# A change to a kernel

A Trainium2 kernel in raw Bass. Each change is traced through the code before it is run; then its result is given, and at the end why.

## The kernel

This version passes the check below. Parts that the changes do not touch are left out, as marked.

~~~python
from contextlib import ExitStack
import numpy as np
import concourse.bass as bass
from concourse import mybir
ALU = mybir.AluOpType
ACT = mybir.ActivationFunctionType
F32 = mybir.dt.float32
F32R = mybir.dt.float32r
BF16 = mybir.dt.bfloat16
F16 = mybir.dt.float16
I32 = mybir.dt.int32
I16 = mybir.dt.int16
# ... lines 13 to 15 left out
N, D, E = 1250, 512, 20000
NE, TOPK = 8, 1250 // 8
TT = 125
NT = N // TT
C = D // 128
ET = 125
NE_T = E // ET
W = 17
# ... lines 24 to 32 left out
WARM, WARMER = 12, 8
CHUNKS = [(0, 416), (416, 832), (832, N)]
PARTS = [(0, 1), (1, 2), (2, 3), (3, 5), (5, 8), (8, NT)]
ON_ACT = (4, 6, 7, 9)
ON_DVE = (0, 1, 2, 3, 5, 8)
LN_EPS, CLIP_EPS, SINKHORN = 1e-5, 1e-6, 8
SLOT = 128
REST = 32
# ... lines 41 to 46 stand in the diff
WAYS = 2 ** RADIX
LANES = WAYS - 1
HALF = NT // 2
MASKED = [(0, 6), (6, NT)]
TP = NE_T // 2
EARLY = 2
CUTS = (slice(0, 112), slice(112, TT))
KB = 1024
def psum_plan():
    uses, filled, readers, turn = {}, [0] * 8, [[] for _ in range(8)], {}
    def use(name, banks, *read_by):
        k = turn.get(banks, 0)
        turn[banks] = k + 1
        b = banks[k % len(banks)]
        uses[name] = (b, filled[b] + 1, readers[b])
        filled[b] += 1
        readers[b] = list(read_by)
    low, high = (0, 1, 2, 3), (4, 5, 6, 7)
    def turned(i):
        if i < NT:
# ... lines 67 to 72 stand in the diff
    for c in range(C):
        use(f"mp{c}", (4, 5, 6), ("mph_ready", c + 1), ("mpl_ready", c + 1))
        if c == 0:
            use("kmt", (7,), ("diag_ready", 1))
        if c == 1:
            use("kmb", (7,), ("k_shift", NT))
# ... lines 79 to 101 left out
    for ch in range(3):
        for f in range(C):
            n = ch * C + f + 1
            use(f"z{ch}_{f}", (low, high, low)[ch], ("zh_ready", n), ("zl_ready", n))
    for i in range(NT):
        use(f"h2_{i}", high, ("h2h_ready", i + 1), ("h2l_ready", i + 1))
    for i in range(NT + 1):
        if i < NT:
# ... lines 110 to 116 stand in the diff
        use(f"sink{r}", (3, 0), ("p_ready", r + 2) if r + 1 < SINKHORN else ("ind_ready", 1))
    for r in range(len(SHIFTS)):
        use(f"rad{r}", (1, 2), ("count_read", r + 1))
    use("rank", (4,), ("tie_ready", 1))
    use("order", (5,), ("place_ready", 1))
    use("slots", (6,), ("idx_ready", 1))
    use("gates", (7,), ("gate_ready", 1))
    for j, c in enumerate(COLUMNS):
# ... lines 125 to 132 stand in the diff
    column, n = {}, 0
    for s in range(VISITS[0]):
        column[0, s] = n
# ... lines 136 to 172 left out
def gps_block(nc, x_in, src_t, dst_t, rows_in, gW1T, gb1, gW2T, gb2, WqT, WkT, Wv, mW1, mW2T,
              gate_w, experts, out):
    plan = psum_plan()
    scratch = nc.dram_tensor("scratch", [N, 2 * D], F32).ap()
    with ExitStack() as ctx:
        base = nc.sbuf_base + (-nc.sbuf_base) % 32
        def at(name, shape, dt, off):
            return nc.alloc_sbuf_tensor_at(name, shape, dt, offset=base + int(off * KB))
        areas = {"a": [197 * KB, int(207.8 * KB)], "p": [125 * KB, 135 * KB], "k": [120 * KB, 125 * KB],
                 "c": [int(161.5 * KB), 173 * KB], "m": [int(189.5 * KB), 197 * KB]}
        def small(name, shape, dt, area):
            size = int(np.prod(shape[1:])) * mybir.dt.size(dt)
            off = areas[area][0]
            areas[area][0] += size + (-size) % 32
            assert areas[area][0] <= areas[area][1], (name, areas[area])
            return at(name, shape, dt, off / KB)
# ... lines 189 to 198 left out
        K = at("K", [128, NT, D], F32, 0)
# ... lines 200 to 223 left out
        AC = at("AC", [128, 2, N - CHUNKS[2][0]], F32R, 192.75)
        Y = at("Y", [128, NT, D], F32, 137.25)
        YT = at("YT", [128, 2, C, TT + 3], F32, 157.5)
        YX = at("YX", [128, RING, 2, D], F32, 137.25)
        FTH, FTL = pair("FT", [128, 2, C, SLOT], 125, 4)
        FTR = at("FTR", [128, C, SLOT], F32, 133)
        FO = at("FO", [128, 4, D], F32, 100)
# ... lines 231 to 237 stand in the diff
        below = small("below", [128, NB], F32, "k")
        EDGE = at("EDGE", [128, 2, NE_T], I32, 121)
        KEYS = at("KEYS", [128, 2, NE_T], F32, 117)
# ... lines 241 to 244 left out
        ESUM = small("ESUM", [128, D], F32, "p")
        ident = small("ident", [128, 128], F32, "a")
        ones = small("ones", [128, 128], F32, "a")
        tri = small("tri", [128, 128], F32, "a")
        iota = small("iota", [128, 128], F16, "a")
        places = small("places", [128, HOTW], F16, "a")
# ... lines 251 to 256 stand in the diff
        RING_S = at("RING_S", [128, RING_B, 128], BF16, 125)
        RING_D = at("RING_D", [128, RING_B, W * NT], BF16, 129)
        start = small("start", [128, NB + 1], F32, "a")
# ... lines 260 to 266 left out
        rstd = small("rstd", [128, 4, NT], F32, "a")
        away = small("away", [128, NT], F32, "a")
        rmax = small("rmax", [128, NT], F32, "a")
        rsum = small("rsum", [128, 2, NT], F32, "a")
# ... lines 271 to 279 stand in the diff
        tri16 = small("tri16", [128, 128], BF16, "c")
        lane = small("lane", [128, LANES], I32, "c")
        ctab = small("ctab", [128, len(SHIFTS), LANES], I32, "c")
# ... lines 283 to 286 left out
        before = small("before", [128, NE, NT + 1], BF16, "c")
# ... lines 288 to 303 left out
        gate = small("gate", [128, 3, NT], BF16, "c")
        gres = small("gres", [128, 2, NT], F32, "c")
        gh = small("gh", [128, 3, NT], BF16, "c")
        tokv = small("tokv", [128, 3, NC], F32, "c")
# ... lines 308 to 312 left out
        PLACE = small("PLACE", [128, NC, NT], F16, "m")
        GATE = small("GATE", [128, 3, NC, NT], BF16, "m")
        PS = [ctx.enter_context(nc.psum_tensor(f"ps{b}", [128, 512], F32)) for b in range(8)]
        def view(name, chunks=C):
            return PS[plan[name][0]].rearrange("p (c t) -> p c t", c=chunks)
        full = [sem(f"bank_full{b}") for b in range(8)]
# ... lines 319 to 325 stand in the diff
            "k_stored kmax_step diag_ready rmax_ready q_exp q_ready k_shift k_exp eh_ready el_ready "
            "esum_step krs_ready e_used vph_ready vpl_ready th_ready tl_ready cph_ready "
            "cpl_ready zero_ready keys_ready again_chain marked visited adj_hi q_inv qth_ready qtl_ready mix_added flag_in "
# ... lines 329 to 335 stand in the diff
        again_used = [sem(f"again_used{s}") for s in range(AGAIN)]
        splits = {"wk": (RAW_K, WKH, WKL), "w2": (RAW_2, W2H, W2L), "w1": (RAW_A, W1H, W1L),
                  "wv": (RAW_A, WVH, WVL), "wq": (RAW_A, WQH, WQL), "g1": (RAW_A, G1H, G1L),
                  "g2": (RAW_G2, G2H, G2L)}
# ... lines 340 to 352 left out
        def reads(eng, name):
            eng.wait_ge(full[plan[name][0]], plan[name][1])
# ... lines 355 to 364 left out
        def counts_of(g):
            lo, hi = group(g)
            return PS[4 + g % 2][0:TT, 0:NT * (hi - lo)].rearrange("p (d k) -> p k d", k=NT)
        def column(j):
            return slice(COLUMNS[j], COLUMNS[j] + 1)
        block = ctx.enter_context(nc.Block())
        @block.sync
        def _(sp):
            def rows(w):
                return w.rearrange("(c p) f -> p c f", p=128)
            def tiles(a, i, n=1):
                return a[TT * i:TT * (i + n), :].rearrange("(i p) f -> p i f", p=TT)
            def load_x(part):
                lo, hi = PARTS[part]
                for p in CUTS:
                    sp.dma_start(X[p, lo:hi, :], tiles(x_in, lo, hi - lo)[p]).then_inc(ld_x[part], 16)
            def load_wk(c):
                sp.dma_start(RAW_K[:, c, :], WkT[128 * c:128 * (c + 1), :]).then_inc(ld_wk[c], 16)
            def load_weight(name, w):
                sp.dma_start(splits[name][0][:], rows(w)).then_inc(loads[name], 16)
            load_x(0)
# ... lines 386 to 391 stand in the diff
                load_x(part)
            sp.dma_start(ROWS[0:TP], rows_in).then_inc(loads["edges"], 16)
            load_weight("w2", mW2T)
            load_weight("w1", mW1)
            for last, name, w in (("w1", "wv", Wv), ("wv", "wq", WqT), ("wq", "g1", gW1T)):
                sp.wait_ge(*hi_of(last, C - 1))
                for c in range(C):
                    sp.wait_ge(*lo_of(last, c))
                load_weight(name, w)
                if name == "wq":
                    sp.wait_ge(done["esum_step"], NT)
                    sp.wait_ge(done["eh_ready"], NT)
                    sp.wait_ge(done["el_ready"], NT)
                    for p in CUTS:
                        sp.dma_start(X[p], tiles(x_in, 0, NT)[p]).then_inc(loads["x_again"], 16)
            sp.wait_ge(done["cpl_ready"], C)
            sp.dma_start(bias[0][0:TT, :], gb1.rearrange("(a f) -> a f", a=1).broadcast_to([TT, D])).then_inc(loads["b1"], 16)
            sp.wait_ge(done["mix_added"], NT)
            load_weight("g2", gW2T)
            sp.dma_start(EDGE[0:ET, 0, :], src_t).then_inc(loads["pairs"], 16)
            sp.dma_start(EDGE[0:ET, 1, :], dst_t).then_inc(loads["pairs"], 16)
            sp.dma_start(bias[1][0:TT, :], gb2.rearrange("(a f) -> a f", a=1).broadcast_to([TT, D])).then_inc(loads["b2"], 16)
            def store_x(i):
                sp.wait_ge(done["x_final"], i + 1)
                for p in CUTS:
                    sp.dma_start(tiles(out, i)[p], X[p, i:i + 1, :]).then_inc(done["st_out"], 16)
                    sp.dma_start(tiles(scratch, i)[p, :, D:2 * D], X[p, i:i + 1, :]).then_inc(done["st_scratch"], 16)
            def store_y(i):
                sp.wait_ge(done["y_ready"], i + 1)
                for p in CUTS:
                    sp.dma_start(tiles(scratch, i)[p, :, 0:D], Y[p, i:i + 1, :]).then_inc(done["st_scratch"], 16)
            def load_expert(e):
                sp.dma_start(RAW_E[e][:], rows(experts[e])).then_inc(loads[f"exp{e}"], 16)
            reads(sp, f"h2_{NT - 1}")
            sp.wait_ge(done["h2_biased"], NT)
            sp.wait_ge(done["zl_ready"], 3 * C)
            sp.dma_start(gw[:], rows(gate_w[0])).then_inc(loads["gate"], 16)
# ... lines 429 to 433 left out
            reads(sp, f"o{NT - 1}")
            for e in range(EARLY, NE - 1):
                load_expert(e)
# ... lines 437 to 446 stand in the diff
        def _(pool):
            count = [0]
            def link(ins):
                count[0] += 1
                ins.then_inc(done["pool_chain"], 1)
                pool.wait_ge(done["pool_chain"], count[0])
            link(nc.gpsimd.memset(ones[:], 1.0))
# ... lines 454 to 463 left out
            def split_lo(name, c):
                raw, hi, lo = splits[name]
                pool.wait_ge(*hi_of(name, c))
                nc.gpsimd.tensor_tensor(lo[:, c, :], raw[:, c, :], hi[:, c, :].bitcast(F32),
                                        ALU.subtract).then_inc(done["w_lo_pool"], 1)
            def rest_of_x(i):
                pool.wait_ge(done["xnh_ready"], i + 1)
                nc.gpsimd.tensor_tensor(XNL[0:TT, i, :], XF[0:TT, i, :], XNH[0:TT, i, :].bitcast(F32),
                                        ALU.subtract).then_inc(done["xnl_ready"], 1)
# ... lines 473 to 488 left out
            for s in range(VISITS[1]):
                n = sum(s < x for x in VISITS[1:])
                o = COLUMN[1, s]
                ins = nc.gpsimd.iota(first[:, o:o + n], [[W * NT, n]], base=W * NT, channel_multiplier=0,
# ... lines 493 to 495 left out
            ins.then_inc(done["ranges"], 1)
# ... lines 497 to 510 left out
            pool.wait_ge(done["st_scratch"], 2 * 16 * len(CUTS) * NT)
            pool.wait_ge(done["from_ready"], 1)
            def gather(j):
                nc.gpsimd.indirect_dma_start(
                    out=YX[0:SLOT, j % RING].rearrange("p a f -> p (a f)"), out_offset=None, in_=scratch,
                    in_offset=bass.IndirectOffsetOnAxis(ap=idx[0:SLOT, 0, column(j)].bitcast(U32), axis=0)).then_inc(gathered[j % RING], 16)
            for j in range(RING):
                gather(j)
            pool.wait_ge(done["st_out"], 16 * len(CUTS) * NT)
            for j in range(NC):
                pool.wait_ge(done["fo_ready"], j + 1)
# ... lines 522 to 528 left out
        def _(pe):
            def opens(name):
                for what, value in plan[name][2]:
                    pe.wait_ge(done[what], value)
                return PS[plan[name][0]]
            def closes(name, ins):
                ins.then_inc(full[plan[name][0]], 1)
            def visits(unit, n):
                for v in VISITS_AT.get((unit, n), ()):
# ... lines 538 to 546 left out
                    pe.matmul(PS[4 + g % 2][0:TT, o:o + width(b)], hot_s(v)[:, 0:TT], hot_d(v, width(b)), start=(s == 0),
                              stop=(s == VISITS[b] - 1), skip_group_check=True).then_inc(done["visited"], 1)
            def terms(ps, stationary, moving, first=True, last=True, between=None, at=1, before=None, unit=None, base=0):
                pairs = [(a, b, c) for c in range(C) for a, b in ((0, 0), (0, 1), (1, 0))]
# ... lines 551 to 565 left out
            def rows_of(t):
                return lambda c: t[:, c, :]
# ... lines 568 to 570 left out
            def warm(n):
                for _ in range(n):
                    pe.matmul(PS[plan["k0"][0]][:, 0:500], HOT_D[:, 0:128], HOT_D[:, 500:1000], start=True, stop=True)
            warm(WARM)
            pe.wait_ge(done["consts"], 1)
            def turn_x(i):
                pe.wait_ge(*xf_of(i))
                opens(f"xt{i}")
                ps = view(f"xt{i}")
                for c in range(C):
                    mm = pe.transpose(ps[:, c, 0:TT], XF[0:TT, i, 128 * c:128 * (c + 1)], ident[0:TT, 0:TT])
                closes(f"xt{i}", mm)
# ... lines 583 to 589 stand in the diff
                kw = dict(between=lambda: turn_x(inside[0]), at=inside[1]) if inside else {}
                tile_product(f"k{i}", i, WKH, WKL, before=wk_ready if i == 0 else None, **kw)
                if i >= 2 and i != 3 and i + 2 < NT:
                    turn_x(i + 2)
            def peak_rows():
                pe.wait_ge(done["diag_ready"], 1)
                closes("kmb", pe.matmul(opens("kmb")[0:TT, :], ones[:, 0:TT], diag[:].rearrange("p c f -> p (c f)"),
# ... lines 597 to 600 left out
            for c in range(C):
# ... lines 602 to 605 left out
                product(f"mp{c}", ps[:], (block_of(W1H, c), block_of(W1L, c)), (rows_of(W2H), rows_of(W2L)), before=add_one,
                        between=peak_rows if c == 1 else None, at=8)
# ... lines 608 to 613 left out
            def tile_ranks():
                pe.wait_ge(done["touched"], 1)
                ps = opens("ranks")[0:TP, 0:2 * NB].rearrange("p (h b) -> p h b", h=2)
                for h in range(2):
                    pe.matmul(ps, tri[0:TP, 0:TP], touch[0:TP, h:h + 1, :].broadcast_to([TP, 2, NB]), start=(h == 0), stop=False,
                              skip_group_check=True)
                closes("ranks", pe.matmul(ps[:, 1, :], ident[0:TP, 0:TP], touch[0:TP, 0, :], start=False, stop=True,
                                          skip_group_check=True))
# ... lines 622 to 699 left out
            def count_again():
# ... lines 701 to 704 left out
                def tiles_again(g, n, opening):
                    for a in range(AGAIN):
                        pe.wait_ge(again[a], g * rounds + n + 1)
                        pe.matmul(ps[:, 0:HOTW], HOT_S[0:ET, a, 0:TT], HOT_D[0:ET, HOTW * a:HOTW * (a + 1)],
                                  start=(opening and a == 0), stop=False, skip_group_check=True).then_inc(again_used[a], 1)
                with pe.Fori(0, NG) as g:
# ... lines 711 to 714 left out
                    pe.matmul(ps[:, 0:2], zero[0:1, 0:TT], zero[0:1, 0:2], start=False, stop=True,
                              skip_group_check=True).then_inc(done["again_full"], 1)
# ... lines 717 to 749 left out
            pe.wait_ge(*lo_of("g2", C - 1))
# ... lines 751 to 754 left out
            def turn_y(i):
                pe.wait_ge(done["y_ready"], i + 1)
                opens(f"yt{i}")
                for c in range(C):
                    mm = pe.transpose(view(f"yt{i}")[:, c, 0:TT], Y[0:TT, i, 128 * c:128 * (c + 1)], ident[0:TT, 0:TT])
                closes(f"yt{i}", mm)
            def turn_last():
                i = NT - 1
                pe.wait_ge(done["x_final"], NT)
                opens(f"yt{i}")
# ... lines 765 to 776 stand in the diff
                for c in range(C):
                    mm = pe.matmul(ps, YT[:, i % 2, c, 0:TT], gw[:, c, :], start=(c == 0), stop=(c == C - 1))
                if i == NT - 1:
                    closes("last", mm)
                elif i == NT - 2:
                    closes("logits", mm)
                else:
                    mm.then_inc(done["yt_used"], 1)
            def collect(i):
# ... lines 786 to 795 stand in the diff
                        pe.matmul(ps, AT[0:TT, k, t], h[0:TT, k, :], start=(k == 0 and n == 0), stop=False)
                if i == 0:
                    pe.wait_ge(done["h2l_ready"], NT)
# ... lines 799 to 804 left out
                with pe.Else():
                    pe.nop()
                pe.matmul(ps, AT[0:TT, NT - 1, t], H2H[0:TT, NT - 1, :], start=False, stop=False)
                closes(f"o{i}", pe.matmul(ps, AT[0:TT, NT - 1, t], H2L[0:TT, NT - 1, :], start=False, stop=True))
            def keep_clock(n, bank):
                for _ in range(n):
# ... lines 811 to 835 stand in the diff
                for h, (lo, hi) in enumerate(MASKED):
                    pe.wait_ge(done["ind_ready"], 2 * r + h + 1)
                    for i in range(lo, hi):
                        mm = pe.matmul(ps[0:TT, 0:NE * LANES], ones16[0:TT, 0:TT], MASK[0:TT, i].rearrange("p e c -> p (e c)"),
                                       start=(i == 0), stop=(i == NT - 1))
                closes(f"rad{r}", mm)
# ... lines 842 to 864 left out
            keep_clock(11, plan["fo1"][0])
            def turn_slot(j):
                pe.wait_ge(gathered[j % RING], 16 * (j // RING + 1))
                opens(f"ft{j}")
                for c in range(C):
                    mm = pe.transpose(view(f"ft{j}")[:, c, 0:SLOT], YX[0:SLOT, j % RING, 0, 128 * c:128 * (c + 1)], ident[0:SLOT, 0:SLOT])
# ... lines 871 to 901 stand in the diff
                return nc.scalar.activation(o, i, ACT.Copy, **kw)
            def split_hi(name, c):
                if name == "wk":
                    act.wait_ge(ld_wk[c], 16)
                else:
                    act.wait_ge(loads[name], 16)
                copy(splits[name][1][:, c, :], splits[name][0][:, c, :]).then_inc(done["w_hi"], 1)
            def ps_of(name):
                return PS[plan[name][0]]
            def root(p):
                w = slice(*PARTS[p])
                act.wait_ge(done["var_ready"], p + 1)
                nc.scalar.activation(rstd[0:TT, 1, w], mv[0:TT, w, 1], ACT.Abs_reciprocal_sqrt, bias=eps[0:TT, 0:1]).then_inc(done["sqrt_ready"], 1)
            def round_x(i):
                act.wait_ge(*xf_of(i))
                copy(XNH[0:TT, i, :], XF[0:TT, i, :]).then_inc(done["xnh_ready"], 1)
            def turned_x(i):
                reads(act, f"xt{i}")
                copy(XTH[:, i, :, 0:TT], view(f"xt{i}")[:, :, 0:TT]).then_inc(done["xth_ready"], 1)
            act.wait_ge(done["eps_ready"], 1)
            nc.scalar.activation(eps[0:TT, 1:2], eps[0:TT, 0:1], ACT.Abs_reciprocal_sqrt)
            def normalise_on_act(i):
                part = next(p for p, (lo, hi) in enumerate(PARTS) if lo <= i < hi)
                act.wait_ge(done["inv_ready"], part + 1)
                nc.scalar.activation(XF[0:TT, i, :], X[0:TT, i, :], ACT.Identity, bias=away[0:TT, i:i + 1],
                                     scale=rstd[0:TT, 2, i:i + 1]).then_inc(done["xf_act"], 1)
            def store_k(i):
                reads(act, f"k{i}")
                copy(K[0:TT, i, :], ps_of(f"k{i}")[0:TT, :]).then_inc(done["k_stored"], 1)
# ... lines 931 to 1002 left out
            for c in range(C):
                reads(act, f"tt{c}")
                copy(TH[:, c, :], ps_of(f"tt{c}")[:]).then_inc(done["th_ready"], 1)
# ... lines 1006 to 1012 left out
            def store_counts(g, v):
                assert g == stored[0]
                stored[0] += 1
                lo, hi = group(g)
                act.wait_ge(done["visited"], v + 1)
                nc.scalar.activation(AT[0:TT, :, lo:hi], counts_of(g), ACT.Copy).then_inc(done["adj_hi"], 1)
            for c in range(C):
                groups_ending(f"vp{c}")
                reads(act, f"vp{c}")
                copy(VPH[:, c, :], ps_of(f"vp{c}")[:]).then_inc(done["vph_ready"], 1)
                split_hi("wq", c)
            def round_q(i):
# ... lines 1025 to 1027 left out
                copy(QTH[:, i % 2, :, 0:TT], view(f"qt{i}")[:, :, 0:TT]).then_inc(done["qth_ready"], 1)
            act.wait_ge(done["krs_ready"], 1)
            for c in range(C):
                groups_ending(f"cp{c}")
                reads(act, f"cp{c}")
                copy(CPH[:, c, :], ps_of(f"cp{c}")[:], scale=krs[:, 1, c:c + 1]).then_inc(done["cph_ready"], 1)
            for i in range(NT):
# ... lines 1035 to 1045 left out
                copy(Q[0:TT, i % 3, :], Q[0:TT, i % 3, :], scale=rsum[0:TT, 1, i:i + 1]).then_inc(done["q_ready"], 1)
# ... lines 1047 to 1053 left out
            for i in range(NT):
                act.wait_ge(done["h1_biased"], i + 1)
                copy(H1H[0:TT, i, :], ps_of(f"h{i}")[0:TT, :]).then_inc(done["h1h_ready"], 1)
# ... lines 1057 to 1059 left out
            for ch, (c0, c1) in enumerate(CHUNKS):
                for f in range(C):
                    reads(act, f"z{ch}_{f}")
                    nc.scalar.activation(ZH[:, f, c0:c1], ps_of(f"z{ch}_{f}")[:, 0:c1 - c0], ACT.Relu).then_inc(done["zh_ready"], 1)
            for i in range(NT):
                act.wait_ge(done["h2_biased"], i + 1)
                copy(H2H[0:TT, i, :], ps_of(f"h2_{i}")[0:TT, :]).then_inc(done["h2h_ready"], 1)
            def copy_yt(i):
                reads(act, f"yt{i}")
                if i >= 2:
                    act.wait_ge(done["yt_used"], i - 1)
                copy(YT[:, i % 2, :, 0:TT], view(f"yt{i}")[:, :, 0:TT]).then_inc(done["yt_ready"], 1)
            def split_expert(e):
                act.wait_ge(loads[f"exp{e}"], 16)
                copy(WEH[e][:], RAW_E[e][:]).then_inc(done["exp_hi"], 1)
# ... lines 1075 to 1085 stand in the diff
            for j, e in enumerate(COLUMNS):
                reads(act, f"ft{j}")
# ... lines 1088 to 1094 stand in the diff
                    copy(FTH[:, e % 2], view(f"ft{j}")).then_inc(done["fth_ready"], 1)
        @block.vector
        def _(dve):
            V = nc.vector
            count = [0]
            def link(ins):
                count[0] += 1
                ins.then_inc(done["dve_chain"], 1)
                dve.wait_ge(done["dve_chain"], count[0])
            def after(name, value):
                dve.wait_ge(done[name], value)
            def ps_of(name):
                return PS[plan[name][0]]
            t = slice(0, TT)
            def inverse_root(i, signal):
# ... lines 1110 to 1112 left out
                V.tensor_scalar(r, v, 1.5, g, ALU.add, ALU.mult).then_inc(done[signal], 1)
            def inverse_roots(w, signal):
# ... lines 1115 to 1118 left out
                V.scalar_tensor_tensor(away[t, w], mv[t, w, 0], -1.0, r, ALU.mult, ALU.mult).then_inc(done[signal], 1)
            def statistics(i):
                for p, (lo, _) in enumerate(PARTS):
                    if lo == i:
                        dve.wait_ge(ld_x[p], 16 * len(CUTS))
                return V.bn_stats(stat[0:TT, i, :], X[0:TT, i, :])
            def moments(p, ins):
                link(ins)
                for i in range(*PARTS[p]):
                    ins = V.bn_aggr(mv[0:TT, i, :], stat[0:TT, i, :])
                ins.then_inc(done["var_ready"], 1)
            def normalise(p):
# ... lines 1131 to 1136 left out
                for i in range(*PARTS[p]):
                    if i in ON_DVE:
                        V.tensor_scalar(XF[0:TT, i, :], X[0:TT, i, :], mv[0:TT, i, 0:1], rstd[0:TT, 2, i:i + 1],
                                        ALU.subtract, ALU.mult).then_inc(done["xf_dve"], 1)
            def x_left(i):
                after("xth_ready", i + 1)
                V.tensor_tensor(XTL[:, i, :, 0:TT], view(f"xt{i}")[:, :, 0:TT], XTH[:, i, :, 0:TT].bitcast(F32),
                                ALU.subtract).then_inc(done["xtl_ready"], 1)
            def split_lo(name, c):
                raw, hi, lo = splits[name]
                dve.wait_ge(*hi_of(name, c))
                V.tensor_tensor(lo[:, c, :], raw[:, c, :], hi[:, c, :].bitcast(F32), ALU.subtract).then_inc(done["w_lo_dve"], 1)
# ... lines 1149 to 1159 left out
            def edges_of_tiles():
                dve.wait_ge(loads["edges"], 16)
# ... lines 1162 to 1164 left out
            normalise(0)
            split_lo("wk", 0)
            moments(1, statistics(1))
# ... lines 1168 to 1173 stand in the diff
            statistics(3)
            moments(3, statistics(4))
            x_left(2)
# ... lines 1177 to 1210 left out
            def row_keys():
                src, dst = ROWS[0:TP, 0], ROWS[0:TP, 1]
                a, part = edge[0:TP, 0], edge[0:TP, 1]
                edge_keys(src, dst, a, part, keys[0:TP, 0], a)
                link(V.tensor_scalar(keys[0:TP, 1], a, 1.0, None, ALU.add))
                V.scalar_tensor_tensor(keys[0:TP, 2], a, 1.0, keys[0:TP, 1], ALU.add, ALU.subtract).then_inc(done["keys_ready"], 1)
# ... lines 1217 to 1237 left out
            def tiles_left():
                link(V.tensor_tensor(left[0:TP], left[0:TP], touch[0:TP], ALU.mult))
                V.tensor_reduce(over[0:TP, 0:1], left[0:TP].rearrange("p h b -> p (h b)"), AX, ALU.add).then_inc(done["flag_in"], 1)
            def chosen_keys():
                reads(dve, "keys")
                V.tensor_tensor(PLACES[0:ET, :], ps_of("keys")[0:ET, 0:NV], first[0:ET, :], ALU.subtract).then_inc(done["place_key"], 1)
# ... lines 1244 to 1254 left out
            def add_exp(i):
                after("k_exp", i + 1)
                if i == 0:
                    ins = V.tensor_copy(ESUM[0:TT, :], K[0:TT, 0, :])
                else:
                    after("esum_step", i)
                    ins = V.tensor_tensor(ESUM[0:TT, :], ESUM[0:TT, :], K[0:TT, i, :], ALU.add)
# ... lines 1262 to 1264 left out
            for c in range(C):
                ins = V.tensor_scalar(diag[:, c, :], ident[:], kmt[:, c:c + 1], None, ALU.mult)
# ... lines 1267 to 1387 left out
            def h2_left(i):
                after("h2h_ready", i + 1)
                V.tensor_tensor(H2L[0:TT, i, :], ps_of(f"h2_{i}")[0:TT, :], H2H[0:TT, i, :].bitcast(F32), ALU.subtract).then_inc(done["h2l_ready"], 1)
            dve.wait_ge(loads["b1"], 16)
# ... lines 1392 to 1399 left out
            dve.wait_ge(loads["pairs"], 32)
            after("flag_ready", 1)
            large = dve.value_load(flag[0:1, 0:1], min_val=0, max_val=1)
            def count_again():
                home, place = KEYS[0:ET, 0, :], KEYS[0:ET, 1, :]
                steps = [0]
                def link_again(ins):
                    steps[0] += 1
                    ins.then_inc(done["again_chain"], 1)
# ... lines 1409 to 1412 left out
                def tiles_again(g, n):
                    lo, hi = group(g)
                    w = HOTW
                    for a in range(AGAIN):
# ... lines 1417 to 1420 left out
                        V.tensor_scalar(HOT_S[0:ET, a, :], iota[0:ET, :], home[:, bass.ds(col, 1)], None, ALU.is_equal).then_inc(again[a], 1)
                for g in range(NG):
                    lo, hi = group(g)
# ... lines 1424 to 1429 left out
                    V.tensor_tensor(AL[0:TT, :, d], ps, AT[0:TT, :, d].bitcast(F32), ALU.subtract).then_inc(done["again_go"], 1)
# ... lines 1431 to 1444 left out
            for ch, (c0, c1) in enumerate(CHUNKS):
                residual(ch * NT, c0, c1)
                for f in range(C):
                    after("zh_ready", ch * C + f + 1)
                    V.scalar_tensor_tensor(ZL[:, f, c0:c1], ps_of(f"z{ch}_{f}")[:, 0:c1 - c0], 0.0, ZH[:, f, c0:c1].bitcast(F32),
                                           ALU.max, ALU.subtract).then_inc(done["zl_ready"], 1)
            dve.wait_ge(loads["b2"], 16)
# ... lines 1452 to 1456 left out
            def expert_left(e, n):
                after("exp_hi", e + 1)
                half = slice(C // 2 * n, C // 2 * (n + 1))
                ins = V.tensor_tensor(WEL[e][:, half, :], RAW_E[e][:, half, :], WEH[e][:, half, :].bitcast(F32),
# ... lines 1461 to 1466 stand in the diff
            def radix_tables():
                after("rconsts", 1)
                for r, s in enumerate(SHIFTS):
# ... lines 1470 to 1473 left out
            for i in range(NT):
                residual((3 + i) * NT, TT * i, TT * (i + 1))
                reads(dve, f"o{i}")
                V.scalar_tensor_tensor(X[0:TT, i, :], ps_of(f"o{i}")[0:TT, :], 0.0, X[0:TT, i, :], ALU.max, ALU.add).then_inc(done["x_final"], 1)
# ... lines 1478 to 1504 stand in the diff
                    normal_row(NT - 1)
                reads(dve, f"sink{r}")
                link(V.reciprocal(s8[t, 1, :], ps_of(f"sink{r}")[t, 0:NE]))
                link(V.tensor_tensor(P8[t], P8[t], s8[t, 1:2, :].broadcast_to([TT, NT, NE]), ALU.mult))
                link(V.tensor_reduce(s10[t, 0, :], P8[t], AX, ALU.add))
# ... lines 1510 to 1553 left out
            V.tensor_tensor(w8[t], ps_of("order")[t, 0:NE * NT].rearrange("p (e i) -> p e i", e=NE), fin,
                            ALU.mult).then_inc(done["place_ready"], 1)
# ... lines 1556 to 1571 left out
            V.tensor_scalar(idx[u, 0, :], ps, -1.0, 0.0, ALU.add, ALU.max).then_inc(done["from_ready"], 1)
            link(V.tensor_scalar(tokv[u, 2, :], ps, 0.0, 8192.0, ALU.is_equal, ALU.mult))
            V.scalar_tensor_tensor(idx[u, 1, :], ps, -1.0, tokv[u, 2, :], ALU.add, ALU.add).then_inc(done["idx_ready"], 1)
# ... lines 1575 to 1585 left out
            for n in range(3):
                ins = V.tensor_tensor(GATE[t, n, 0:NE], fin, gh[t, n:n + 1, :].broadcast_to([TT, NE, NT]), ALU.mult)
            ins.then_inc(done["gate_in"], 1)
            reads(dve, "gates")
            V.tensor_reduce(tokv[u, 1, :], ps_of("gates")[u, 0:3 * NC].rearrange("p (n c) -> p c n", n=3), AX,
                            ALU.add).then_inc(done["gate_ready"], 1)
            after("gate_ready", 1)
            after("idx_ready", 1)
            def weigh(j):
                reads(dve, f"fo{j}")
                if COLUMNS[j] >= NE:
                    after("rest_ready", 4 * (NC - COLUMNS[j]))
# ... lines 1598 to 1617 stand in the diff
def kernel(**inputs):
    import numpy as _np
    import concourse.bacc as _bacc
# ... lines 1621 to 1647 left out
~~~

## The check

Each version is built for the chip and then run in the instruction-level simulator with its race detector on. The run must end, and the outputs must be finite and agree with the reference within bounds. A version can fail by a data race, a semaphore race, a deadlock, NaN or inf, wrong values, a read of memory that it has not written, or a refusal by the build. The simulator fills memory that was never written with NaN and refuses most reads of bytes that still belong to an earlier tile. The race detector takes semaphore waits and drains, with what follows from them, as order. Queue order serves between TensorE's matmuls and transposes, except in the row-tile case below; on another engine it does not order a compute instruction's write after an earlier compute instruction's read, whatever the distance. It also counts as data races, when nothing orders them, two engines on one PSUM bank and 32-partition quadrant, reads included; two matmuls from different row tiles of one tiling mode into one bank and quadrant; and two Pool instructions in which different Q7 cores both read or both write the same 16 partitions, the cores being counted from each operand's start partition. A wait on an engine's compute instruction covers its earlier compute instructions. Most reads of SBUF or PSUM bytes last written under another tensor's name are refused, padding included.

## Change 1, to the kernel above

~~~diff
--- before.py
+++ after.py
@@ -41,6 +41,7 @@
 GROUPS = NE // 4
 NC = NE + GROUPS
 COLUMNS = [NE + 1, *range(NE), NE]
+LEFT_ORDER = [1, 0, *range(2, NE)]
 RING = 6
 RADIX = 3
 SHIFTS = list(range(27, -1, -RADIX))
@@ -67,6 +68,7 @@
             use(f"xt{i}", high, ("xth_ready", i + 1), ("xtl_ready", i + 1))
     turned(0)
     turned(1)
+    use("gsums", (3,), ("gsum_ready", 1))
     for i in range(NT):
         use(f"k{i}", low, ("k_stored", i + 1), ("kmax_step", i + 1))
         turned(i + 2)
@@ -110,7 +112,6 @@
             use(f"o{i}", low, ("x_final", i + 1))
         if i:
             use(f"yt{i - 1}", (4, 5, 6), ("yt_ready", i))
-    use("gsums", (7,), ("gsum_ready", 1))
     use("logits", (7,), ("p_ready", 1))
     use("last", (2,), ("p_ready", 1))
     for r in range(SINKHORN):
@@ -125,8 +126,9 @@
         if c < NE:
             use(f"ft{j}", (0, 1), ("fth_ready", c + 1), ("ftl_ready", c + 1))
         else:
-            use(f"ft{j}", (0, 1), ("ftr_ready", NC - c))
+            use(f"ft{j}", (0, 1), ("ftr_half", NC - c), ("ftr_ready", NC - c))
         use(f"fo{j}", (2, 3), ("fo_ready", j + 1))
+    use("foot", (0,), ("fo_ready", NC))
     return uses
 def block_columns():
     edges = [min(W * b, N) for b in range(NB + 1)]
@@ -231,7 +233,7 @@
         experts_at = [pair(f"WE{e}", [128, C, D], o) for e, o in enumerate((109, 173, 20, 36, 52, 68, 84, 0))]
         WEH, WEL = [p[0] for p in experts_at], [p[1] for p in experts_at]
         RAW_E = [at(f"RAW_E{e}", [128, C, D], F32, o + 8) for e, o in enumerate((109, 173, 20, 36, 52, 68, 84, 0))]
-        RAW_AGAIN = [at(f"RAW_AGAIN{e}", [128, C, D], F32, o) for e, o in enumerate((109, 117, 173, 181))]
+        RAW_AGAIN = [at(f"RAW_AGAIN{e}", [128, C, D], F32, o) for e, o in ((1, 109), (2, 173), (3, 181))]
         KMAX = small("KMAX", [128, D], F32, "k")
         ROWS = small("ROWS", [128, 2, 2, ET], I32, "k")
         touch = small("touch", [128, 2, NB], F32, "k")
@@ -251,6 +253,8 @@
         HOME = small("HOME", [128, NV], F32, "a")
         PLACES = small("PLACES", [128, NV], F32, "a")
         keys = at("keys", [128, 3, 2, ET], F16, areas["a"][0] / KB)
+        LEFT_0 = [at("LEFT_0a", [128, 2, D], F32R, 16), at("LEFT_0b", [128, 1, D], F32R, 135),
+                  at("LEFT_0c", [128, 1, D], F32R, areas["a"][0] / KB)]
         HOT_S = small("HOT_S", [128, RING_A, 128], BF16, "a")
         edge = at("edge", [128, 2, 2, ET], F32, areas["a"][0] / KB)
         HOT_D = small("HOT_D", [128, RING_A * W * NT], BF16, "a")
@@ -271,9 +275,11 @@
         kmt = small("kmt", [128, C], F32, "a")
         krs = small("krs", [128, 2, C], F32, "a")
         flag = small("flag", [128, 1], I32, "a")
+        gw1 = small("gw1", [128, C, NE], F32, "a")
+        gate_sum = small("gate_sum", [128, NE], F32, "a")
         gw = small("gw", [128, C, NE], F32, "c")
         P8 = small("P8", [128, NT, NE], F32, "c")
-        gsum = small("gsum", [128, 3, NE], F32, "c")
+        last8 = small("last8", [128, 2, NE], F32, "c")
         s8 = small("s8", [128, 2, NE], F32, "c")
         s10 = small("s10", [128, 2, NT], F32, "c")
         ones16 = small("ones16", [128, 128], BF16, "c")
@@ -319,7 +325,7 @@
         ld_x = [sem(f"ld_x{p}") for p in range(len(PARTS))]
         ld_wk = [sem(f"ld_wk{c}") for c in range(C)]
         loads = {n: sem(f"ld_{n}") for n in ("edges", "w1", "w2", "wq", "wv", "b1", "b2", "g1",
-                                             "g2", "gate", "pairs", "x_again", *(f"again{g}" for g in range(4)), *(f"exp{e}" for e in range(NE)))}
+                                             "g2", "gate", "gate1", "pairs", "x_again", *(f"again{g}" for g in range(1, 4)), *(f"exp{e}" for e in range(NE)))}
         done = {n: sem(n) for n in (
             "consts rconsts ranges eps_ready w_hi w_lo_dve w_lo_pool exp_hi el_split dve_chain pool_chain var_ready sqrt_ready inv_ready xf_act xf_dve xnh_ready "
             "xnl_ready xth_ready xtl_ready grp_ready touched sel_ready home_ready place_key mph_ready mpl_ready "
@@ -329,7 +335,7 @@
             "flag_ready again_full again_go zh_ready zl_ready ac_ready ac_used h1_biased h1h_ready h1l_ready h2_biased h2h_ready h2l_ready "
             "x_final var2_ready sqrt2_ready inv2_ready y_ready yt_ready yt_used p_ready ind_ready "
             "gsum_ready from_ready count_read rank_in tie_ready order_in place_ready route_ready idx_ready gate_in gate_ready st_scratch "
-            "st_out ftr_ready fth_ready ftl_ready rest_ready fo_ready").split()}
+            "st_out ftr_ready ftr_half fth_ready ftl_ready rest_ready rest_half fo_ready").split()}
         gathered = [sem(f"gathered{r}") for r in range(RING)]
         scattered = [sem(f"scattered{s}") for s in range(4)]
         again = [sem(f"again{s}") for s in range(AGAIN)]
@@ -386,6 +392,7 @@
             load_wk(0)
             load_wk(1)
             load_x(1)
+            sp.dma_start(gw1[:], rows(gate_w[0])).then_inc(loads["gate1"], 16)
             load_wk(2)
             load_wk(3)
             for part in range(2, len(PARTS)):
@@ -437,10 +444,9 @@
             sp.wait_ge(done["st_out"], 16 * len(CUTS) * NT)
             sp.wait_ge(done["st_scratch"], 2 * 16 * len(CUTS) * NT)
             load_expert(NE - 1)
-            for g in range(4):
-                if g % 2 == 0:
-                    reads(sp, f"fo{1 + g // 2}")
-                sp.dma_start(RAW_AGAIN[g][:], rows(experts[g])).then_inc(loads[f"again{g}"], 16)
+            for g in range(1, 4):
+                reads(sp, f"fo{1 if g == 1 else 2}")
+                sp.dma_start(RAW_AGAIN[g - 1][:], rows(experts[g])).then_inc(loads[f"again{g}"], 16)
             for s in range(4):
                 sp.wait_ge(scattered[s], 16 * len(range(s, NC, 4)))
         @block.gpsimd
@@ -583,7 +589,12 @@
             def wk_ready(c):
                 pe.wait_ge(*lo_of("wk", c))
             turn_x(0)
-            warm(WARMER)
+            pe.wait_ge(loads["gate1"], 16)
+            ps = opens("gsums")
+            for c in range(C):
+                mm = pe.matmul(ps[0:TT, 0:NE], ones[:, 0:TT], gw1[:, c, :], start=(c == 0), stop=(c == C - 1))
+            closes("gsums", mm)
+            warm(WARMER - 4)
             for i in range(NT):
                 pe.wait_ge(done["xtl_ready"], i + 1)
                 inside = {0: (1, 4), 1: (2, 4), 2: (3, 5), 4: (5, 3)}.get(i)
@@ -765,12 +776,6 @@
                 for c in range(C):
                     mm = pe.transpose(view(f"yt{i}")[:, c, 0:TT], X[0:TT, i, 128 * c:128 * (c + 1)], ident[0:TT, 0:TT])
                 closes(f"yt{i}", mm)
-            def gate_sums():
-                pe.wait_ge(loads["gate"], 16)
-                ps = opens("gsums")
-                for c in range(C):
-                    mm = pe.matmul(ps[0:TT, 0:NE], ones[:, 0:TT], gw[:, c, :], start=(c == 0), stop=(c == C - 1))
-                closes("gsums", mm)
             def logits(i):
                 pe.wait_ge(done["yt_ready"], i + 1)
                 ps = opens("last")[0:TT, 0:NE] if i == NT - 1 else PS[plan["logits"][0]][0:TT, NE * i:NE * (i + 1)]
@@ -786,10 +791,6 @@
                 ps = opens(f"o{i}")[0:TT, :]
                 t = slice(TT * i, TT * (i + 1))
                 for k in range(NT - 1):
-                    if i == NT - 1 and k == 4:
-                        logits(NT - 3)
-                    if i == NT - 1 and k == NT - 2:
-                        turn_y(NT - 2)
                     if i == 0:
                         pe.wait_ge(done["h2l_ready"], k + 1)
                     for n, h in enumerate((H2H, H2L)):
@@ -811,25 +812,23 @@
                     pe.matmul(PS[bank][:], WEH[0][:, 0, 0:128], WEH[0][:, 0, :], start=True, stop=True)
             for i in range(NT):
                 collect(i)
-                if 1 <= i < NT - 1:
+                if i:
                     turn_y(i - 1)
-                if i == 1:
-                    gate_sums()
                 if i == 2:
                     opens("logits")
-                if 2 <= i < NT - 1:
+                    pe.wait_ge(loads["gate"], 16)
+                if i >= 2:
                     logits(i - 2)
+            turn_last()
             logits(NT - 2)
-            turn_last()
+            logits(NT - 1)
             pe.wait_ge(done["exp_hi"], 1)
-            keep_clock(2, plan[f"o{NT - 3}"][0])
-            logits(NT - 1)
-            keep_clock(2, plan[f"o{NT - 3}"][0])
+            keep_clock(3, plan[f"o{NT - 3}"][0])
             for r in range(SINKHORN):
                 pe.wait_ge(done["p_ready"], r + 1)
                 closes(f"sink{r}", pe.matmul(opens(f"sink{r}")[0:TT, 0:NE], ones[0:TT, 0:TT], s8[0:TT, 0, :],
                                              start=True, stop=True))
-                keep_clock(4 if r + 1 < SINKHORN else 8, plan["order"][0])
+                keep_clock(6 if r + 1 < SINKHORN else 8, plan["order"][0])
             pe.wait_ge(done["rconsts"], 1)
             for r in range(len(SHIFTS)):
                 ps = opens(f"rad{r}")
@@ -871,31 +870,41 @@
                 closes(f"ft{j}", mm)
             def expert(j, between):
                 e = COLUMNS[j]
-                pe.wait_ge(done["el_split"], e + 1)
+                pe.wait_ge(done["el_split"], LEFT_ORDER.index(e) + 1)
                 pe.wait_ge(done["ftl_ready"], e + 1)
                 product(f"fo{j}", opens(f"fo{j}")[0:SLOT, :],
-                        (lambda c: FTH[:, e % 2, c, :], lambda c: FTL[:, e % 2, c, :]), (rows_of(WEH[e]), rows_of(WEL[e])),
+                        (lambda c: FTH[:, e % 2, c, :], lambda c: FTL[:, e % 2, c, :]), (rows_of(WEH[e]), left_of(e)),
                         between=between, at=3)
-            def rests(j, raw):
-                pe.wait_ge(done["ftr_ready"], NC - COLUMNS[j])
-                ps = opens(f"fo{j}")
-                for c in range(C):
-                    for q in range(4):
-                        p = slice(REST * q, REST * (q + 1))
-                        mm = pe.matmul(ps[p, :], FTR[:, c, p], raw[q][:, c, :], start=(c == 0), stop=(c == C - 1), skip_group_check=True)
-                        if c == C - 1:
-                            mm.then_inc(done["rest_ready"], 1)
-                closes(f"fo{j}", pe.nop())
+            def left_of(e):
+                if e:
+                    return rows_of(WEL[e])
+                return lambda c: LEFT_0[max(c - 1, 0)][:, c if c < 2 else 0, :]
+            def rests(j, raw, between=None):
+                pe.wait_ge(done["ftr_half"], NC - COLUMNS[j])
+                parts = [(f"fo{j}", 0, D)] if between is not None else [(f"fo{j}", 0, D // 2), ("foot", D // 2, D)]
+                for name, lo, hi in parts:
+                    ps = opens(name)
+                    for c in range(C):
+                        if c == 2:
+                            pe.wait_ge(done["ftr_ready"], NC - COLUMNS[j])
+                            if between is not None:
+                                between()
+                        for q in range(4):
+                            p = slice(REST * q, REST * (q + 1))
+                            mm = pe.matmul(ps[p, 0:hi - lo], FTR[:, c, p], raw[q][:, c, lo:hi], start=(c == 0), stop=(c == C - 1),
+                                           skip_group_check=True)
+                            if c == C - 1:
+                                mm.then_inc(done["rest_ready"], 1)
+                    closes(name, pe.nop())
             turn_slot(0)
-            turn_slot(1)
             for e in range(4, NE):
                 pe.wait_ge(loads[f"exp{e}"], 16)
-            rests(0, RAW_E[4:NE])
+            rests(0, RAW_E[4:NE], lambda: turn_slot(1))
             for j in range(1, NC - 1):
                 expert(j, lambda: turn_slot(j + 1))
-            for g in range(4):
+            for g in range(1, 4):
                 pe.wait_ge(loads[f"again{g}"], 16)
-            rests(NC - 1, RAW_AGAIN)
+            rests(NC - 1, [RAW_E[0], *RAW_AGAIN])
         @block.scalar
         def _(act):
             def copy(o, i, **kw):
@@ -1075,11 +1084,14 @@
             for i in range(NT + 1):
                 if 4 <= i < 4 + EARLY:
                     split_expert(i - 4)
+                if i == NT - 1:
+                    copy_yt(i - 1)
+                    copy_yt(i)
                 if i < NT:
                     act.wait_ge(done["var2_ready"], i + 1)
                     nc.scalar.activation(rstd[0:TT, 1, i:i + 1], mv[0:TT, i, 1:2], ACT.Abs_reciprocal_sqrt,
                                          bias=eps[0:TT, 0:1]).then_inc(done["sqrt2_ready"], 1)
-                if i:
+                if 0 < i < NT - 1:
                     copy_yt(i - 1)
             for e in range(EARLY, NE):
                 split_expert(e)
@@ -1088,7 +1100,8 @@
                 if e >= NE:
                     if j:
                         act.wait_ge(done["rest_ready"], 4)
-                    copy(FTR[:], view(f"ft{j}")).then_inc(done["ftr_ready"], 1)
+                    copy(FTR[:, 0:2], view(f"ft{j}")[:, 0:2]).then_inc(done["ftr_half"], 1)
+                    copy(FTR[:, 2:C], view(f"ft{j}")[:, 2:C]).then_inc(done["ftr_ready"], 1)
                 else:
                     if e >= 2:
                         reads(act, f"fo{j - 2}")
@@ -1168,6 +1181,8 @@
             x_left(0)
             normalise(1)
             split_lo("wk", 3)
+            reads(dve, "gsums")
+            V.tensor_copy(gate_sum[t], ps_of("gsums")[t, 0:NE]).then_inc(done["gsum_ready"], 1)
             moments(2, statistics(2))
             x_left(1)
             normalise(2)
@@ -1461,6 +1476,12 @@
                                       ALU.subtract)
                 if n == 1:
                     ins.then_inc(done["el_split"], 1)
+            def first_left():
+                dve.wait_ge(done["st_out"], 16 * len(CUTS) * NT)
+                dve.wait_ge(done["st_scratch"], 2 * 16 * len(CUTS) * NT)
+                for o, part in zip(LEFT_0, (slice(0, 2), slice(2, 3), slice(3, 4))):
+                    ins = V.tensor_tensor(o[:], RAW_E[0][:, part, :], WEH[0][:, part, :].bitcast(F32), ALU.subtract)
+                ins.then_inc(done["el_split"], 1)
             def normal_row(i):
                 V.tensor_scalar(Y[0:TT, i, :], X[0:TT, i, :], mv[0:TT, i, 0:1], rstd[0:TT, 2, i:i + 1],
                                 ALU.subtract, ALU.mult).then_inc(done["y_ready"], 1)
@@ -1478,27 +1499,23 @@
                 after("x_final", i + 1)
                 link(V.bn_stats(stat[0:TT, i, :], X[0:TT, i, :]))
                 V.bn_aggr(mv[0:TT, i, :], stat[0:TT, i, :]).then_inc(done["var2_ready"], 1)
-                if i == NT - 1:
-                    reads(dve, "logits")
-                    V.tensor_scalar(P8[t, 0:i, :], ps_of("logits")[t, 0:i * NE].rearrange("p (i e) -> p i e", e=NE), CLIP_EPS, None, ALU.max)
                 after("sqrt2_ready", i + 1)
                 inverse_root(i, "inv2_ready")
                 after("inv2_ready", i + 1)
                 if i < NT - 1:
                     normal_row(i)
-                if 4 <= i < 4 + 2 * EARLY:
-                    expert_left((i - 4) // 2, (i - 4) % 2)
-                if i == 1:
-                    reads(dve, "gsums")
-                    V.tensor_copy(gsum[t, 0, :], ps_of("gsums")[t, 0:NE]).then_inc(done["gsum_ready"], 1)
-                if i == 3:
+                if i in (5, 6):
+                    expert_left(1, i - 5)
+                if i == 7:
                     radix_tables()
             i = NT - 1
             link(V.scalar_tensor_tensor(away[t, i:i + 1], mv[t, i, 0:1], -1.0, rstd[t, 2, i:i + 1], ALU.mult, ALU.mult))
-            link(V.tensor_scalar(gsum[t, 1, :], gsum[t, 0, :], away[t, i:i + 1], None, ALU.mult))
+            link(V.tensor_scalar(last8[t, 0, :], gate_sum[t], away[t, i:i + 1], None, ALU.mult))
+            reads(dve, "logits")
+            V.tensor_scalar(P8[t, 0:i, :], ps_of("logits")[t, 0:i * NE].rearrange("p (i e) -> p i e", e=NE), CLIP_EPS, None, ALU.max)
             reads(dve, "last")
-            link(V.scalar_tensor_tensor(gsum[t, 2, :], ps_of("last")[t, 0:NE], rstd[t, 2, i:i + 1], gsum[t, 1, :], ALU.mult, ALU.add))
-            link(V.tensor_scalar(P8[t, i, :], gsum[t, 2, :], CLIP_EPS, None, ALU.max))
+            link(V.scalar_tensor_tensor(last8[t, 1, :], ps_of("last")[t, 0:NE], rstd[t, 2, i:i + 1], last8[t, 0, :], ALU.mult, ALU.add))
+            link(V.tensor_scalar(P8[t, i, :], last8[t, 1, :], CLIP_EPS, None, ALU.max))
             for r in range(SINKHORN):
                 V.tensor_reduce(s8[t, 0, :], P8[t].rearrange("p i e -> p e i"), AX, ALU.add).then_inc(done["p_ready"], 1)
                 if r == 0:
@@ -1598,20 +1615,26 @@
                 dve.wait_ge(gathered[j % RING], 16 * (j // RING + 1))
                 if j >= 4:
                     dve.wait_ge(scattered[j % 4], 16 * (j // 4))
-                V.scalar_tensor_tensor(FO[u, j % 4, :], ps_of(f"fo{j}")[u, :], tokv[u, 1, column(j)], YX[u, j % RING, 1, :],
-                                       ALU.mult, ALU.add).then_inc(done["fo_ready"], 1)
-            lefts = [(e, n) for e in range(EARLY, NE) for n in range(2)]
-            for e, n in lefts[0:2]:
-                expert_left(e, n)
+                for name, lo, hi in ([(f"fo{j}", 0, D)] if j + 1 < NC else [(f"fo{j}", 0, D // 2), ("foot", D // 2, D)]):
+                    if lo:
+                        reads(dve, name)
+                        after("rest_ready", 12)
+                    ins = V.scalar_tensor_tensor(FO[u, j % 4, lo:hi], ps_of(name)[u, 0:hi - lo], tokv[u, 1, column(j)],
+                                                 YX[u, j % RING, 1, lo:hi], ALU.mult, ALU.add)
+                ins.then_inc(done["fo_ready"], 1)
+            lefts = [(e, n) for e in range(2, NE) for n in range(2)]
+            first_left()
+            for k in lefts[0:2]:
+                expert_left(*k)
             for j, e in enumerate(COLUMNS):
                 if e < NE:
                     after("fth_ready", e + 1)
                     V.tensor_tensor(FTL[:, e % 2], view(f"ft{j}"), FTH[:, e % 2].bitcast(F32), ALU.subtract).then_inc(done["ftl_ready"], 1)
-                for k in {0: lefts[2:4], 1: lefts[5:6], 3: lefts[8:9]}.get(e, ()):
+                for k in {0: lefts[2:3], 1: lefts[4:5], 3: lefts[7:8], 5: lefts[10:11]}.get(e, ()):
                     expert_left(*k)
                 if j:
                     weigh(j - 1)
-                for k in {0: lefts[4:5], 1: lefts[6:7], 2: lefts[7:8], 3: lefts[9:10], 4: lefts[10:11], 5: lefts[11:12]}.get(e, ()):
+                for k in {0: lefts[3:4], 1: lefts[5:6], 2: lefts[6:7], 3: lefts[8:9], 4: lefts[9:10], 5: lefts[11:12]}.get(e, ()):
                     expert_left(*k)
             weigh(NC - 1)
 _OUT = ((N, D), "float32")
~~~

### Trace

1. The hunks, in order.
- `LEFT_ORDER` sets the order of the `el_split` increments.
- `gsums` moves from bank 7 to bank 3, ahead of the `k{i}` uses.
- The rest-column `ft{j}` gains the reader `ftr_half`; a new use `foot` takes bank 0.
- `RAW_AGAIN` shrinks to three tensors at 109, 173 and 181 KB.
- New `LEFT_0` pieces at 16 KB, 135 KB and over `HOT_S`; new `gw1` and `gate_sum` in area a; `gsum` becomes `last8`.
- New semaphores `gate1`, `ftr_half`, `rest_half`; `again0` is gone.
- SP loads `gw1` early and reloads experts 1 to 3 only.
- PE runs the gate sums at the start; `collect`, `turn_y`, `logits` and `keep_clock` are reordered.
- `expert` uses `left_of`; `rests` splits by halves.
- ACT moves `copy_yt(8)` and `copy_yt(9)` and copies `FTR` in two parts.
- DVE copies `gate_sum` early, adds `first_left`, moves the `logits` read, splits the last `weigh` and reschedules `lefts`.

2. Early gate sums on bank 3. `gsums` is the first use of bank 3, so `full[3]` reaches 1 and DVE's `reads(dve, "gsums")` waits for it. `k3` inherits `("gsum_ready", 1)` as the reader to wait for. PE waits on `consts` before `turn_x(0)`; the memset of `ones` is the first linked Pool instruction, and the line that raises `consts` is left out. `warm` writes `k0`'s bank 0, not bank 3. The matmuls need only `gate1`, which SP issues with no wait in front, so no cycle forms. `gate_sum` is read much later on DVE, behind many `link` waits.

3. Bank 7 without `gsums`. `logits` now inherits the readers of the earlier use. The `high` rotation: ten `xt` uses, then others, then `h2_{i}`; the last use of bank 7 before `logits` is an `h2` tile, with readers `h2h_ready` and `h2l_ready`. `opens("logits")` at i == 2 waits for both. The wait on `loads["gate"]` is kept just before `logits(0)`, so `gw` is loaded.

4. The order at the end on PE and ACT. PE: `collect(9)`, `turn_y(8)`, `logits(7)`, `turn_last()`, `logits(8)`, `logits(9)`. ACT at i = 9 runs `copy_yt(8)` and `copy_yt(9)` before the square root of tile 9.
- `yt8` needs `y_ready` 9, which needs `sqrt2_ready` 9, raised at ACT's i = 8.
- `copy_yt(8)` needs `yt_used` 7, from `logits(6)`.
- `copy_yt(9)` needs `yt_used` 8, from `logits(7)`, and `x_final` 10 through `turn_last`, raised before DVE's `after("sqrt2_ready", 10)`.
- `reads(dve, "logits")` now follows `inv2_ready` 10, and `logits(8)` needs only `yt_ready` 9.
No wait points back on itself.

5. `keep_clock(3, ...)` on `o7`'s bank. Its reader is `x_final` 8, and `turn_last` waited for 10. The weights `WEH[0]` are covered by `exp_hi` 1. The write is ordered.

6. `el_split` counts. DVE raises 1 at i = 6 for expert 1 (`exp_hi` 2, from ACT's i = 5), 2 in `first_left`, and 3 for expert 2 in `lefts[0:2]`. `lefts` has 12 entries: expert 3 ends at index 3 (e = 0), 4 at 5 (e = 1), 5 at 7 (e = 3, before `weigh`), 6 at 9 (e = 4), 7 at 11 (e = 5). Indices 2 to 11 each occur once, in order. Does PE's `expert` for e = 5 (j = 6, value 6) block? DVE's trip e = 3 is j = 4 and needs `ft4`, which is turned inside `expert(3)`. It is met early; experts 6 and 7 close likewise.

7. `RAW_E[0]` and the remainder. `WEL[0]` shares 117 KB with `RAW_E[0]`. Expert 0's remainder now goes to `LEFT_0`, so `RAW_E[0]` keeps its raw data under its own name. `left_of(0)` maps c = 0, 1, 2, 3 to `LEFT_0a[:,0]`, `LEFT_0a[:,1]`, `LEFT_0b[:,0]` and `LEFT_0c[:,0]`, matching `slice(0,2)`, `slice(2,3)` and `slice(3,4)`. `WEH[0]` is covered by the earlier wait `exp_hi` 2.

8. Places of `LEFT_0`.
- `LEFT_0a` is 4 KB at 16 to 20, between expert 7's pair (0 to 16) and expert 2's (from 20). The line that places `X` is left out. `first_left` waits for all of `st_out` and `st_scratch`, the same waits that precede the load of expert 7 at 8 KB. ACT does not read `X` late, and PE's read in `turn_last` is ordered through `reads(dve, "last")`.
- `LEFT_0b` covers 135 to 137 KB: `FTR` ends at 133 + 2 = 135 and `YX` starts at 137.25.
- `LEFT_0c` is 2048 bytes from `HOT_S`'s start; `RING_A` is left out. `keys` (1500 bytes) lies at the same start, and `HOT_D` follows `HOT_S`. Their readers belong to the warm-up matmuls and the adjacency phase, which precede the `o{i}` banks DVE has read.

9. `RAW_AGAIN`. 109 is `WEH[0]`, last read by `fo1`; SP waits for `fo1`. 173 and 181 are expert 1's pair, last read by `fo2`; SP waits for `fo2`. `keep_clock` reads of `WEH[0]` precede `fo1` on PE. DVE's reads precede `el_split` 1 and 2, which PE waited for. The list `[RAW_E[0], 1, 2, 3]` keeps the quadrant order.

10. `rests(0)` with `turn_slot(1)` inside. `ft1` is bank 1 and `fo0` is bank 2, so the accumulation bits of the open group are untouched. ACT's two copies read `ft0` in bank 0, and `ft2` waits for both `ftr_half` 1 and `ftr_ready` 1 (NC − 9 = 1). Chunks 0 and 1 follow `ftr_half`, and chunks 2 and 3 follow `ftr_ready`. At j = 9 both values are 2, and ACT's overwrite of `FTR` waits `rest_ready` 4, which covers all earlier matmuls.

11. The last column. `fo9` is bank 3, columns 0 to 255, and `rest_ready` goes from 5 to 8; the kept wait is 4 × (10 − 8) = 8. `foot` is bank 0, and `rest_ready` goes from 9 to 12; `after("rest_ready", 12)` matches. The Trainium skill, "PSUM — Partial Sum Buffer", warns that an increment on a nop is no completion signal, and these two waits on the matmuls supply one. Is bank 0 free when `foot` writes? The last `ft` there is `ft8` (column 7), with readers `fth_ready` 8 and `ftl_ready` 8, and `opens("foot")` waits for both. DVE reads bank 3 while PE writes bank 0. The two `FO` writes are disjoint, and the single `fo_ready` increment on the second covers the first.

12. Space in area a. Growth is 128 + 32 = 160 bytes against a limit of about 10.8 KB; the sizes `NV`, `HOTW` and `RING_A` are left out, so no total can be formed.

13. Weighing. No traced wait forms a cycle, every semaphore count agrees, and each new bank use has a closing wait. The riskiest new access is the write of `LEFT_0a` at 16 KB, closed by `dve.wait_ge(done["st_scratch"], 2 * 16 * len(CUTS) * NT)` and the `st_out` wait beside it. The remaining doubt lies in the unprinted extent under `LEFT_0c` and the area total. The forecast is a pass.

Verdict before the run: it passes the check (chance of passing: 72 in 100).

### Result

The version passed the check. It also gave the right result on a Trainium2 chip.

## Why change 1 passed

A near version failed with a data race:

~~~text
PsumBankConflict: PSUM bank conflict (core 0): Activation READ(ps0) and the earlier DVE READ(ps0) both use PSUM bank 0, partitions 0-31, and nothing orders them: the earlier instruction is DVE instruction #1085 and engine Activation is only synchronized with DVE instructions through #1080.
Prior Instruction I-8147 : DVE TensorCopy wait:S[bank_full0]>=21 out=[dt.float32@FTR_104_set+256:[[512, 128], [1, 256]]] in=[dt.float32@ps0_set+256:[[512, 128], [1, 256]]]  update:S[ftr_ready]++1
[cut]
~~~

From that version to this one:

~~~diff
--- before.py
+++ after.py
@@ -1102,4 +1102,5 @@
                         act.wait_ge(done["rest_ready"], 4)
                     copy(FTR[:, 0:2], view(f"ft{j}")[:, 0:2]).then_inc(done["ftr_half"], 1)
+                    copy(FTR[:, 2:C], view(f"ft{j}")[:, 2:C]).then_inc(done["ftr_ready"], 1)
                 else:
                     if e >= 2:
@@ -1623,16 +1624,8 @@
                 ins.then_inc(done["fo_ready"], 1)
             lefts = [(e, n) for e in range(2, NE) for n in range(2)]
-            def rest_rows(j):
-                reads(dve, f"ft{j}")
-                if j:
-                    after("rest_ready", 4)
-                V.tensor_copy(FTR[:, 2:C], view(f"ft{j}")[:, 2:C]).then_inc(done["ftr_ready"], 1)
             first_left()
-            rest_rows(0)
             for k in lefts[0:2]:
                 expert_left(*k)
             for j, e in enumerate(COLUMNS):
-                if j == NC - 1:
-                    rest_rows(j)
                 if e < NE:
                     after("fth_ready", e + 1)
~~~

The weakest place is the split evacuation of the rest-column bank `ft{j}` into `FTR`. Both halves lie in one PSUM bank and cover all four quadrants. The passing version keeps both reads on ACT: `copy(FTR[:, 0:2], ...)` raises `ftr_half` and `copy(FTR[:, 2:C], ...)` raises `ftr_ready`. The plan lists both semaphores as readers, so the next transpose into that bank waits for them.

In the near version `rest_rows` read the second half on DVE. It waited on `reads(dve, f"ft{j}")` and, for j > 0, on `rest_ready` 4, but never on `ftr_half`. Both engines were released by the same bank-full count.

The message names that DVE copy: I-8147 waits `bank_full0>=21`, reads `ps0_set+256` for 256 elements (chunks 2 and 3) and raises `ftr_ready`. Bank 0 makes it `ft0`, since the `(0, 1)` rotation puts `ft9` in bank 1. The ACT instruction is cut off; it is likely the copy of chunks 0 and 1.

The rule comes from the Trainium skill, "PSUM — Partial Sum Buffer": two engines on one bank and quadrant collide, read against read and on disjoint columns too. The message agrees. DVE's other `ft` reads are protected by `after("fth_ready", e + 1)`. The near version on a chip: not run.

The trace in hindsight. Step 10 decided it: "ACT's two copies read `ft0` in bank 0", and `ft2` waits for both semaphores at 1. It did not state that keeping both reads on one engine is what avoids the bank conflict. Step 11's counts recompute to 8 and 12.

Several steps rested on left-out lines: step 2 (`consts` covering `ones`), step 3 (which `h2` tile is bank 7's previous user), step 8 (the place of `X`, `RING_A`), step 12 (the area total), and the body of `product` behind steps 6 and 9. The passing build settles the area total; the clean simulator run and the chip result settle `LEFT_0a` and `LEFT_0c` for these inputs.

To carry over. When the evacuation of one PSUM bank is split into column halves, check that both reads are on one engine or that the second engine waits on the first's semaphore. A shared wait on the matmul does not order two readers of the same bank and quadrant.
